# A change to a kernel

A Trainium2 kernel in Tile for eight cores. Each change is traced through the code before it is run; then its result is given, and at the end why.

## The inputs

From the reference program:

~~~python
kernel_name = 'mk_adaln_d1_jaxref_r8_2bd802'
~~~

The reference program's inputs, by name, type and shape, before any split over the cores:

~~~text
L0_attn_x: bfloat16 [8, 512, 128]
L0_attn_Wqkv: bfloat16 [384, 128]
L0_attn_bqkv: bfloat16 [384]
L0_attn_Wout: bfloat16 [128, 128]
L0_attn_bout: bfloat16 [128]
L0_attn_gamma: bfloat16 [128]
L0_attn_beta: bfloat16 [128]
L0_ffn_ln1_w: bfloat16 [128]
L0_ffn_ln1_b: bfloat16 [128]
L0_ffn_w_qkv: bfloat16 [128, 384]
L0_ffn_w_proj: bfloat16 [128, 128]
L0_ffn_ln2_w: bfloat16 [128]
L0_ffn_ln2_b: bfloat16 [128]
L0_ffn_gate_w: bfloat16 [128, 8]
L0_ffn_gate_b: bfloat16 [8]
L0_ffn_w1: bfloat16 [8, 128, 512]
L0_ffn_w2: bfloat16 [8, 512, 128]
L0_c: bfloat16 [8, 128]
L0_wmod: bfloat16 [128, 768]
~~~

## The kernel

This version passes the check below.

~~~python
import random
import numpy as np
import concourse.bass as bass
import concourse.tile as tile
from concourse import mybir
F32 = mybir.dt.float32
BF = mybir.dt.bfloat16
FH = mybir.dt.float16
U32 = mybir.dt.uint32
A = mybir.AluOpType
AF = mybir.ActivationFunctionType
PSUM = bass.MemoryType.PSUM
P = 128
NT = 4
H = 16
HE = 8
NE = 8
ROWS_A = ["bq", "bk", "bv", "one", "eps", "eps2"]
ROWS_B = ["ln2w", "ln2b", "gate_b"]
ROWS_C = ["bout", "gamma", "beta"]
RI = {n: i for rows in (ROWS_A, ROWS_B, ROWS_C) for i, n in enumerate(rows)}
NR = len(ROWS_A)
EPS = 1e-4 * 8 ** 0.5
SHIFT = 72.0
DEN_MIN, DEN_MAX = 1e-31, 1e31
TILE_BIAS = 2.0
TICK, TICK0, WARM = 3.4133, 1.6, 3300
FILL, FILL0 = 0.427, 1.0
class PTile:
    def __init__(self, pool, shape, dt):
        self.pool, self.shape, self.dt, self.t = pool, shape, dt, None
    def __getitem__(self, k):
        return self.t[k]
class Sched:
    JOINT = ("exp", "tanh")
    OUT = {"pe": 0.2, "act": 0.19, "dve": 0.14, "pool": 0.09}
    def __init__(self, pools):
        self.pools, self.ops, self.avail, self.tile = pools, [], {}, 0
    def ptile(self, pool, shape, dt=F32):
        return PTile(pool, shape, dt)
    def op(self, eng, dur, fn, r=(), w=(), cols=0, fixed=False):
        self.ops.append(dict(eng=eng, dur=dur, fn=fn, r=list(r), w=list(w), tile=self.tile, i=len(self.ops), cols=cols, fixed=fixed))
    def prepare(self):
        ops = self.ops
        lastw, readers, users = {}, {}, {}
        for o in ops:
            pred = set()
            for k in o["r"]:
                pred.update(lastw.get(k, ()))
                readers.setdefault(k, []).append(o["i"])
            for k in o["w"]:
                if k in self.JOINT:
                    lastw.setdefault(k, []).append(o["i"])
                else:
                    pred.update(lastw.get(k, ()))
                    pred.update(readers.get(k, ()))
                    lastw[k] = [o["i"]]
                    readers[k] = []
            pred.discard(o["i"])
            o["ps"] = set(x for x in o["r"] + o["w"] if isinstance(x, PTile))
            for k in o["ps"]:
                users.setdefault(k, []).append(o["i"])
            o["new"] = [k for k in o["w"] if isinstance(k, PTile) and users[k] == [o["i"]]]
            o["pred"] = pred
            o["t0"] = max([self.avail.get(k, 0.0) for k in o["r"] if isinstance(k, str)] + [0.0])
        self.users = users
        self.succ = [[] for _ in ops]
        for o in ops:
            for p in o["pred"]:
                self.succ[p].append((o["i"], self.OUT[ops[p]["eng"]] if ops[p]["eng"] != o["eng"] or o["eng"] == "dve" else 0.0))
        self.cpl = [0.0] * len(ops)
        for o in reversed(ops):
            i = o["i"]
            self.cpl[i] = o["dur"] + max([self.cpl[j] + lat for j, lat in self.succ[i]] + [0.0])
    def plan(self, extra=None, dm=None):
        ops = self.ops
        prio = [self.cpl[o["i"]] - TILE_BIAS * o["tile"] for o in ops]
        if extra:
            prio = [p + e for p, e in zip(prio, extra)]
        dm = dm or [0] * len(ops)
        npred = [len(o["pred"]) for o in ops]
        rt = [o["t0"] for o in ops]
        ready = {e: [] for e in ("pe", "act", "dve", "pool")}
        for o in ops:
            if not o["pred"]:
                ready[o["eng"]].append(o["i"])
        free = dict.fromkeys(ready, 0.0)
        slots = {p: [0.0] * n for p, (_, n) in self.pools.items()}
        where, start, order = {}, [0.0] * len(ops), []
        left = {k: len(v) for k, v in self.users.items()}
        ticks = {}
        end = 0.0
        def clock(t):
            k = int((t + TICK0) / TICK)
            return 1.0 if ticks.get(k - 1, 0) < WARM else 0.615 if ticks.get(k - 2, 0) >= WARM else 0.5
        def stream(t, dur, cols, fixed=False):
            rem = dur
            while True:
                f = 1.0 if fixed else clock(t)
                k = int((t + TICK0) / TICK)
                can = ((k + 1) * TICK - TICK0 - t) / f
                if can >= rem:
                    ticks[k] = ticks.get(k, 0) + cols * rem / dur
                    return t + rem * f
                ticks[k] = ticks.get(k, 0) + cols * can / dur
                rem -= can
                t = (k + 1) * TICK - TICK0 + 1e-6
        todo = len(ops)
        while todo:
            todo -= 1
            best = None
            for e, lst in ready.items():
                cand = []
                for i in lst:
                    t = rt[i]
                    for k in ops[i]["new"]:
                        av = [x for x in slots[k.pool] if x is not None]
                        t = max(t, min(av)) if av else None
                        if t is None:
                            break
                    if t is not None:
                        cand.append((t, i))
                if not cand:
                    continue
                te = max(free[e], min(cand)[0])
                p, i = max((prio[i], -i) for t, i in cand if t <= te + 0.02)
                key = (te, -p, -i)
                if best is None or key < best:
                    best = key
            if best is None:
                return 1e9, None, None, None
            te, _, i = best
            o = ops[i]
            if o["eng"] == "pe":
                t = max(free["pe"], FILL0)
                while t < te:
                    f = clock(t)
                    n = min(512, int((te - t - 0.02) / (f * FILL) * 512))
                    if n < 96:
                        break
                    order.append(-n)
                    t = stream(t, FILL * n / 512, n)
            for k in o["new"]:
                where[k] = min((x, n) for n, x in enumerate(slots[k.pool]) if x is not None)[1]
                slots[k.pool][where[k]] = None
            start[i] = te
            fin = te + o["dur"]
            if o["eng"] == "pe":
                fin = stream(te, o["dur"] + dm[i] * FILL, o["cols"] + 512 * dm[i], o["fixed"])
            o["rdur"] = fin - te
            end = max(end, fin)
            free[o["eng"]] = fin
            ready[o["eng"]].remove(i)
            order.append(i)
            for k in o["ps"]:
                left[k] -= 1
                if left[k] == 0:
                    slots[k.pool][where[k]] = fin + 0.1
            for j, lat in self.succ[i]:
                npred[j] -= 1
                rt[j] = max(rt[j], fin + lat)
                if npred[j] == 0:
                    ready[ops[j]["eng"]].append(j)
        return end, order, where, start
    def search(self, rounds, seed=1):
        rnd = random.Random(seed)
        n = len(self.ops)
        best, ex, dm = self.plan()[0], [0.0] * n, [0] * n
        padded = [o["i"] for o in self.ops if o["eng"] == "pe"]
        for _ in range(rounds):
            new, nd = list(ex), list(dm)
            kind = rnd.random()
            if kind < 0.3:
                for i in rnd.sample(range(n), 4):
                    new[i] += rnd.gauss(0, 6)
            elif kind < 0.55:
                a = rnd.randrange(n)
                d = rnd.gauss(0, 5)
                for i in range(a, min(n, a + rnd.randrange(2, 40))):
                    new[i] += d
            elif kind < 0.75:
                t, e, d = rnd.randrange(NT), rnd.choice(("pe", "act", "dve", "pool")), rnd.gauss(0, 3)
                for o in self.ops:
                    if o["tile"] == t and o["eng"] == e:
                        new[o["i"]] += d
            else:
                a, v = rnd.randrange(len(padded)), rnd.randrange(3)
                for i in padded[a:a + rnd.randrange(1, 8)]:
                    nd[i] = v
            v = self.plan(new, nd)[0]
            if v <= best:
                best, ex, dm = v, new, nd
        return best, ex, dm
    def run(self, rounds=0):
        self.prepare()
        _, ex, dm = self.search(rounds) if rounds else (0, None, None)
        end, order, where, start = self.plan(ex, dm)
        ops, users = self.ops, self.users
        for i in order:
            if i < 0:
                self.fill(-i)
                continue
            o = ops[i]
            o["start"] = start[i]
            for k in o["new"]:
                k.t = self.pools[k.pool][0].tile(k.shape, k.dt, name=f"{k.pool}{where[k]}")
            if dm and dm[i]:
                for _ in range(dm[i]):
                    self.fill(512)
            o["fn"]()
        self.end = end
    def emit(self):
        n = {p: 0 for p in self.pools}
        for o in self.ops:
            for k in o["w"]:
                if isinstance(k, PTile) and k.t is None:
                    pool, c = self.pools[k.pool]
                    k.t = pool.tile(k.shape, k.dt, name=f"{k.pool}{n[k.pool] % c}")
                    n[k.pool] += 1
            o["fn"]()
def input_shard_spec():
    ax = ("core_a", "core_b", "hbm")
    return {"L0_attn_x": (ax, None, None), "L0_c": (ax, None)}
def _consts():
    ident = np.eye(P, dtype=np.float32)
    causal = np.triu(np.ones((64, 64), np.float32))
    causal = np.concatenate([causal, causal], axis=0)
    m16 = (np.arange(P)[:, None] // HE == np.arange(H)[None, :]).astype(np.float32)
    hm = np.repeat(m16.reshape(P, 4, 4).sum(1), P, axis=1)
    bd = np.repeat(m16, HE + 1, axis=1)
    code = np.concatenate([ident * (e + 1) - 1 for e in range(NE)], axis=1)
    iota8 = np.tile(np.arange(NE, dtype=np.float32), (P, 1))
    sel = np.zeros((NR, NR, P), np.float32)
    for r in range(NR):
        sel[r, r] = 1
    e1 = np.float32(1e-4)
    seq = np.zeros((NR, 2, P), np.float32)
    for k in range(2):
        seq[k, k] = 1
        seq[3, k] = 1
        seq[4, k] = np.float16(e1)
        seq[5, k] = e1 - np.float32(np.float16(e1))
    ones2 = np.zeros((NR, P), np.float32)
    ones2[0] = 1
    f = lambda *t: np.concatenate(t, axis=1).astype(np.float16)
    return f(ident), f(sel.reshape(NR, -1), ones2, seq.reshape(NR, -1)), f(causal, hm, bd), f(iota8, code)
def kernel(tc, ins, outs):
    nc = tc.nc
    out = outs[0]
    I = {k[3:]: v for k, v in ins.items()}
    x, c = I["attn_x"], I["c"]
    tabs = [nc.inline_tensor(t, name=n) for t, n in zip(_consts(), ("t_id", "t_sel", "t_mask", "t_code"))]
    from contextlib import ExitStack
    with ExitStack() as st:
        cp = st.enter_context(tc.tile_pool(name="cp", bufs=1))
        wk = st.enter_context(tc.tile_pool(name="wk", bufs=NT))
        sp = st.enter_context(tc.tile_pool(name="sp", bufs=1, space=PSUM))
        mp = st.enter_context(tc.tile_pool(name="mp", bufs=1, space=PSUM))
        sch = Sched({"m": (mp, 3), "s": (sp, 2)})
        fb = st.enter_context(tc.tile_pool(name="fb", bufs=1, space=PSUM)).tile([P, 512], F32, name="fb")
        op, ptile = sch.op, sch.ptile
        def load(shape, dt, name, src, eng=nc.sync):
            t = cp.tile(shape, dt, name=name)
            eng.dma_start(out=t[:], in_=src)
            return t
        def row(v, r=1):
            return v[:].rearrange("(r d) -> r d", r=r)
        def col(v):
            return v.rearrange("(p o) -> p o", o=1)
        veca = cp.tile([len(ROWS_A), P], BF, name="veca")
        vecc = cp.tile([len(ROWS_C), P], BF, name="vecc")
        nc.gpsimd.memset(veca[:], 1.0)
        vecb = cp.tile([len(ROWS_B), P], BF, name="vecb")
        nc.gpsimd.memset(vecb[:], 0.0)
        xt = load([P, NT, P], BF, "xt", x[0].rearrange("(t p) d -> p t d", p=P))
        ccol = load([P, 1], BF, "ccol", col(c[0]), nc.scalar)
        wmod = load([P, 6 * P], BF, "wmod", I["wmod"][:], nc.scalar)
        ident_t = load([P, P], FH, "ident", tabs[0][:])
        wq_n = load([P, 3, P], BF, "wq_n", I["attn_Wqkv"].rearrange("(j p) d -> p j d", p=P))
        nc.sync.dma_start(out=veca[0:3, :], in_=row(I["attn_bqkv"], 3))
        sel_t = load([NR, NR * P + P + 2 * P], FH, "sel_t", tabs[1][:])
        nc.sync.dma_start(out=vecc[0:1, :], in_=row(I["attn_bout"]))
        nc.sync.dma_start(out=vecc[1:2, :], in_=row(I["attn_gamma"]))
        nc.sync.dma_start(out=vecc[2:3, :], in_=row(I["attn_beta"]))
        wo_n = load([P, P], BF, "wo_n", I["attn_Wout"][:])
        masks = load([P, P * 4 + 64 + 144], FH, "masks", tabs[2][:])
        lncol = cp.tile([P, 2], BF, name="lncol")
        nc.sync.dma_start(out=lncol[:, 0:1], in_=col(I["ffn_ln1_w"]))
        nc.sync.dma_start(out=lncol[:, 1:2], in_=col(I["ffn_ln1_b"]))
        w2qkv = load([P, 3 * P], BF, "w2qkv", I["ffn_w_qkv"][:])
        wproj = load([P, P], BF, "wproj", I["ffn_w_proj"][:])
        nc.sync.dma_start(out=vecb[0:1, :], in_=row(I["ffn_ln2_w"]))
        nc.sync.dma_start(out=vecb[1:2, :], in_=row(I["ffn_ln2_b"]))
        nc.sync.dma_start(out=vecb[2:3, 0:NE], in_=row(I["ffn_gate_b"]))
        gw = load([P, NE], BF, "gw", I["ffn_gate_w"][:])
        codes = load([P, NE + NE * P], FH, "codes", tabs[3][:])
        w1 = load([P, NE, 512], BF, "w1", I["ffn_w1"].rearrange("e d h -> d e h"))
        w2 = cp.tile([P, 4, NE, P], BF, name="w2")
        for cc_ in range(4):
            nc.sync.dma_start(out=w2[:, cc_], in_=I["ffn_w2"][:, cc_ * P:(cc_ + 1) * P, :].rearrange("e p d -> p e d"))
        sch.avail.update({"xt": 2.9, "ccol": 3.3, "wmod": 4.5, "ident": 3.4, "wq_n": 4.3, "veca": 5.2, "sel": 5.6, "vecc": 6.6,
                          "wo_n": 7.0, "masks": 7.6, "lncol": 8.5, "w2qkv": 9.0, "wproj": 9.5, "vecb": 11.0, "codes": 12.0,
                          "w1": 16.0, "w2": 20.0})
        onesp = cp.tile([P, P], FH, name="onesp")
        nc.gpsimd.memset(onesp[:], 1.0)
        ident = ident_t[:]
        def sel(r, n=P):
            k = next(len(rows) for rows in (ROWS_A, ROWS_B, ROWS_C) if r in rows)
            return sel_t[0:k, RI[r] * P:RI[r] * P + n]
        seq = sel_t[:, NR * P + P:]
        causal = masks[:, 0:64]
        hmd = masks[:, 64:64 + 512].rearrange("p (j t) -> p j t", j=4)
        bd = masks[:, 576:576 + 144]
        iota8 = codes[:, 0:NE]
        code = codes[:, NE:NE + NE * P]
        nhalf = cp.tile([P, 4], F32, name="nhalf")
        nc.gpsimd.memset(nhalf[:], -0.5)
        wz = cp.tile([P, 512], BF, name="wz")
        nc.vector.memset(wz[:], 0.0)
        sch.fill = lambda n: T.matmul(fb[:, 0:n], wz[:, 0:P], wz[:, 0:n], start=True, stop=True)
        V, G, S, T = nc.vector, nc.gpsimd, nc.scalar, nc.tensor
        th = cp.tile([P, 1], F32, name="th")
        sc = cp.tile([P, 1], FH, name="sc")
        wT = cp.tile([P, 3, P], BF, name="wT")
        mods = cp.tile([P, 2], F32, name="mods")
        scb = cp.tile([P, P], FH, name="scb")
        lncf = cp.tile([P, 2], F32, name="lncf")
        mb = cp.tile([P, 4, P], F32, name="mb")
        gg = cp.tile([P, 2, P], F32, name="gg")
        sg = cp.tile([P, 2, P], F32, name="sg")
        gam = cp.tile([P, P], F32, name="gam")
        gbe = cp.tile([P, P], F32, name="gbe")
        cb1 = cp.tile([P, P], F32, name="cb1")
        xb = cp.tile([P, NT, P], F32, name="xb")
        va = cp.tile([P, 3, P], F32, name="va")
        vb = cp.tile([P, 2, P], F32, name="vb")
        wof = cp.tile([P, P], F32, name="wof")
        wo2 = cp.tile([P, 2, P], FH, name="wo2")
        wsum = cp.tile([P, 2], F32, name="wsum")
        bof = cp.tile([1, P], F32, name="bof")
        bsum = cp.tile([1, 2], F32, name="bsum")
        bo2 = cp.tile([1, 2, P], FH, name="bo2")
        def setup():
            op("act", 0.1, lambda: S.activation(th[:], ccol[:], AF.Tanh, scale=0.5), ["ccol"], ["th"])
            op("dve", 0.07, lambda: V.scalar_tensor_tensor(out=sc[:], in0=th[:], scalar=1.0, in1=ccol[:], op0=A.add, op1=A.mult), ["th", "ccol"], ["sc"])
            wp = ptile("m", [P, 3, P])
            def f():
                for j in range(3):
                    T.matmul(wp[:, j, :], wq_n[:, j, :], ident, start=(j == 0), stop=(j == 2))
            op("pe", 0.6, f, ["wq_n", "ident"], [wp])
            op("act", 0.37, lambda: S.copy(wT[:], wp[:]), [wp], ["wT"])
            mo_ = ptile("m", [P, 2])
            def f():
                for j in range(2):
                    T.matmul(mo_[:, j:j + 1], wmod[:, j * P:(j + 1) * P], sc[:], start=(j == 0), stop=(j == 1))
            op("pe", 0.2, f, ["wmod", "sc"], [mo_])
            def f():
                V.tensor_scalar(out=mods[:, 0:1], in0=mo_[:, 0:1], scalar1=0.5, scalar2=None, op0=A.mult)
                V.tensor_scalar(out=mods[:, 1:2], in0=mo_[:, 1:2], scalar1=0.5, scalar2=1.0, op0=A.mult, op1=A.add)
            op("dve", 0.13, f, [mo_], ["mods"])
            op("pool", 0.23, lambda: G.tensor_copy(out=scb[:], in_=sc[:, 0:1].to_broadcast([P, P])), ["sc"], ["scb"])
            mbp = ptile("m", [P, 4, P])
            op("pe", 0.53, lambda: T.matmul(mbp[:], scb[:], wmod[:, 2 * P:6 * P], start=True, stop=True), ["scb", "wmod"], [mbp])
            op("act", 0.48, lambda: S.activation(mb[:], mbp[:], AF.Copy, scale=0.5), [mbp], ["mb"])
            def clamp(k, src):
                nm = f"g{k}"
                op("pool", 0.6, lambda: G.tensor_scalar(out=sg[:, k, :], in0=src, scalar1=0.0, scalar2=2.0, op0=A.is_ge, op1=A.mult), ["mb"], ["s" + nm])
                op("pool", 0.26, lambda: G.tensor_scalar(out=sg[:, k, :], in0=sg[:, k, :], scalar1=-1.0, scalar2=1.0, op0=A.add, op1=A.mult), ["s" + nm], ["s" + nm])
                op("pool", 0.4, lambda: G.tensor_tensor(out=gg[:, k, :], in0=sg[:, k, :], in1=src, op=A.mult), ["s" + nm, "mb"], [nm])
                op("pool", 0.49, lambda: G.tensor_scalar(out=gg[:, k, :], in0=gg[:, k, :], scalar1=0.25, scalar2=None, op0=A.max), [nm], [nm])
                op("pool", 0.4, lambda: G.tensor_tensor(out=gg[:, k, :], in0=sg[:, k, :], in1=gg[:, k, :], op=A.mult), ["s" + nm, nm], [nm])
            clamp(0, mb[:, 0, :])
            vap = ptile("m", [P, 3, P])
            def f():
                for k, r in enumerate(("gamma", "beta", "bout")):
                    T.matmul(vap[:, k, :], sel(r), vecc[:], start=(k == 0), stop=(k == 2))
            op("pe", 0.6, f, ["vecc", "sel"], [vap])
            op("act", 0.37, lambda: S.copy(va[:], vap[:]), [vap], ["va"])
            op("pool", 0.41, lambda: G.tensor_tensor(out=gam[:], in0=gg[:, 0, :], in1=va[:, 0, :], op=A.mult), ["g0", "va"], ["gam"])
            wop = ptile("m", [P, P])
            op("pe", 0.22, lambda: T.matmul(wop[:], wo_n[:], ident, start=True, stop=True), ["wo_n", "ident"], [wop])
            def f():
                V.tensor_reduce(out=wsum[:, 0:1], in_=wop[:], axis=mybir.AxisListType.X, op=A.add)
                V.tensor_reduce(out=bsum[:, 0:1], in_=va[0:1, 2, :], axis=mybir.AxisListType.X, op=A.add)
                V.tensor_scalar(out=wsum[:, 1:2], in0=wsum[:, 0:1], scalar1=1.0 / P, scalar2=None, op0=A.mult)
                V.tensor_scalar(out=bsum[:, 1:2], in0=bsum[:, 0:1], scalar1=1.0 / P, scalar2=None, op0=A.mult)
                V.tensor_scalar(out=wof[:], in0=wop[:], scalar1=wsum[:, 1:2], scalar2=None, op0=A.subtract)
                V.tensor_scalar(out=bof[:], in0=va[0:1, 2, :], scalar1=bsum[:, 1:2], scalar2=None, op0=A.subtract)
            op("dve", 1.05, f, [wop, "va"], ["wof"])
            op("pool", 0.23, lambda: G.tensor_copy(out=wo2[:, 0, :], in_=wof[:]), ["wof"], ["wo2"])
            op("pool", 0.41, lambda: G.tensor_tensor(out=wo2[:, 1, :], in0=wof[:], in1=gam[:], op=A.mult), ["wof", "gam"], ["wo2"])
            op("pool", 0.23, lambda: G.tensor_copy(out=bo2[:, 0, :], in_=bof[:]), ["wof"], ["wo2"])
            op("pool", 0.41, lambda: G.tensor_tensor(out=bo2[:, 1, :], in0=bof[:], in1=gam[0:1, :], op=A.mult), ["wof", "gam"], ["wo2"])
            op("pool", 0.41, lambda: G.tensor_tensor(out=gbe[:], in0=gg[:, 0, :], in1=va[:, 1, :], op=A.mult), ["g0", "va"], ["gbe"])
            for i in range(NT):
                op("pool", 0.38, lambda i=i: G.tensor_tensor(out=xb[:, i, :], in0=xt[:, i, :], in1=gbe[:], op=A.add), ["xt", "gbe"], [f"xb{i}"])
                if i == 0:
                    op("pool", 0.26, lambda: G.tensor_scalar(out=cb1[:], in0=mb[:, 2, :], scalar1=1.0, scalar2=1.0, op0=A.add, op1=A.mult), ["mb"], ["cb1"])
                    op("pool", 0.13, lambda: G.tensor_copy(out=lncf[:], in_=lncol[:]), ["lncol"], ["lncf"])
            vbp = ptile("m", [P, 2, P])
            def f():
                for k, r in enumerate(("ln2w", "ln2b")):
                    T.matmul(vbp[:, k, :], sel(r), vecb[:], start=(k == 0), stop=(k == 1))
            op("pe", 0.4, f, ["vecb", "sel"], [vbp])
            op("act", 0.27, lambda: S.copy(vb[:], vbp[:]), [vbp], ["vb"])
            clamp(1, mb[:, 3, :])
        def rstd(tag, src_keys, stat, scale=None, eps=1e-5, sch=sch):
            op = sch.op
            ve = wk.tile([P, 1], F32, name="ve" + tag)
            rs = wk.tile([P, 1], F32, name="rs" + tag)
            if scale is None:
                op("pool", 0.175, lambda: G.tensor_scalar(out=ve[:], in0=stat, scalar1=eps, scalar2=None, op0=A.add), src_keys, [ve.name])
            else:
                op("pool", 0.175, lambda: G.tensor_scalar(out=ve[:], in0=stat, scalar1=scale, scalar2=eps, op0=A.mult, op1=A.add), src_keys, [ve.name])
            op("pool", 0.505, lambda: G.tensor_tensor(out=rs[:], in0=ve[:], in1=nhalf[:, 0:1], op=A.pow), [ve.name], [rs.name])
            return rs[:], rs.name
        def ln_stats(tag, keys, src, sch=sch):
            op = sch.op
            s6 = wk.tile([P, 6], F32, name="s6" + tag)
            mv = wk.tile([P, 2], F32, name="mv" + tag)
            op("dve", 0.2, lambda: V.bn_stats(out=s6[:], in_=src()), keys, [s6.name])
            op("dve", 0.075, lambda: V.bn_aggr(out=mv[:], in_=s6[:]), [s6.name], [mv.name])
            rs, rk = rstd(tag, [mv.name], mv[:, 1:2], sch=sch)
            return mv[:, 0:1], mv.name, rs, rk
        hT = cp.tile([P, NT, P], FH, name="hT")
        qk = cp.tile([P, NT, 2, P], FH, name="qk")
        vones = cp.tile([P, NT, H, 9], FH, name="vones")
        nc.gpsimd.memset(vones[:, :, :, 8:9], 1.0)
        v2 = cp.tile([P, NT, H, 9], FH, name="v2")
        nc.gpsimd.memset(v2[:, :, :, 8:9], 1.0)
        ktok = cp.tile([P, NT, P], FH, name="ktok")
        x1 = cp.tile([P, NT, P], F32, name="x1")
        h2h = cp.tile([P, NT, P], FH, name="h2h")
        q2 = cp.tile([P, NT, P], FH, name="q2")
        k2m = cp.tile([P, NT, 4, P], FH, name="k2m")
        kr = cp.tile([P, 2], F32, name="kr")
        pt = cp.tile([P, NT, NT, H, P], BF, name="pt")
        fin = cp.tile([P, NT, P], BF, name="fin")
        every = cp.tile([P, NT, 8, P], BF, name="every")
        def stage_a(i):
            sch.tile = i
            n = str(i)
            mu, mk, rs, rk = ln_stats("x", ["xt"], lambda: xt[:, i, :])
            xh = wk.tile([P, P], FH, name="xh")
            op("dve", 0.223, lambda: V.tensor_scalar(out=xh[:], in0=xt[:, i, :], scalar1=mu, scalar2=rs, op0=A.subtract, op1=A.mult), ["xt", mk, rk], ["xh" + n])
            xT = ptile("m", [P, P], FH)
            op("pe", 0.15, lambda: T.transpose(xT[:], xh[:], ident), ["xh" + n, "ident"], [xT], cols=128)
            op("act", 0.344, lambda: S.activation(hT[:, i, :], xT[:], AF.Identity, scale=mods[:, 1:2], bias=mods[:, 0:1]), [xT, "mods"], ["hT" + n])
            qkp = ptile("m", [P, 3, P])
            def f():
                T.matmul(qkp[:, 0:2, :], veca[:], seq, start=True, stop=False)
                T.matmul(qkp[:, 2, :], sel("bv"), veca[:], start=False, stop=False)
            op("pe", 0.37, f, ["veca", "sel", "xh" + n], [qkp], cols=18)
            def f():
                for j in range(2):
                    T.matmul(qkp[:, j, :], wT[:, j, :], hT[:, i, :], start=False, stop=False)
                T.matmul(qkp[:, 2, :], hT[:, i, :], wT[:, 2, :], start=False, stop=True)
            op("pe", 0.4, f, ["wT", "hT" + n], [qkp], cols=384)
            ee = wk.tile([P, 2, P], F32, name="ee")
            op("act", 0.264, lambda: S.activation(ee[:], qkp[:, 0:2, :], AF.Exp, bias=-1.0001), [qkp], ["ee" + n])
            op("act", 0.158, lambda: S.copy(vones[:, i, :, 0:8], qkp[:, 2, :].rearrange("p (h f) -> p h f", h=H)), [qkp], ["vones" + n])
            op("dve", 0.2, lambda: V.tensor_scalar(out=ee[:], in0=ee[:], scalar1=1.0, scalar2=1e-4, op0=A.min, op1=A.add), ["ee" + n], ["ee" + n])
            op("dve", 0.331, lambda: V.tensor_tensor(out=qk[:, i], in0=ee[:], in1=qkp[:, 0:2, :], op=A.max), ["ee" + n, qkp], ["qk" + n])
            km = wk.tile([P, 4, P], FH, name="km")
            op("dve", 0.335, lambda: V.tensor_tensor(out=km[:], in0=qk[:, i, 1, None, :].to_broadcast([P, 4, P]), in1=hmd, op=A.mult), ["qk" + n, "masks"], ["km" + n])
            kT = ptile("m", [P, P], FH)
            op("pe", 0.15, lambda: T.transpose(kT[:], qk[:, i, 1, :], ident), ["qk" + n], [kT], cols=128)
            op("act", 0.158, lambda: S.copy(ktok[:, i, :], kT[:]), [kT], ["ktok" + n])
            am = wk.tile([P, 4, 4, 64], BF, name="am", bufs=3)
            for half in range(2):
                sps = ptile("s", [P, 2, 8, 64])
                def f(half=half, sps=sps):
                    for s in range(2):
                        for j in range(4):
                            for g2 in range(2):
                                g = 2 * half + g2
                                T.matmul(sps[64 * s:64 * s + 64, g2, j, :], km[32 * g:32 * g + 32, j, 64 * s:64 * s + 64],
                                         qk[32 * g:32 * g + 32, i, 0, 64 * s:64 * s + 64], start=True, stop=True)
                op("pe", 0.3, f, ["km" + n, "qk" + n], [sps], cols=256)
                op("dve", 0.602, lambda half=half, sps=sps: V.tensor_tensor(
                    out=am[:, 2 * half:2 * half + 2], in0=sps[:, :, 0:4, :],
                    in1=causal[:, None, None, :].to_broadcast([P, 2, 4, 64]), op=A.mult), [sps, "masks"], [f"am{n}{half}"])
            ss = [1] if i == 0 else [0, 1]
            kv = ptile("m", [P, 2, 144])
            def f():
                for t in range(i):
                    T.matmul(kv[:], ktok[:, t, :], vones[:, t].rearrange("p h f -> p (h f)")[:, None, :].to_broadcast([P, 2, 144]), start=(t == 0), stop=False)
                T.matmul(kv[:, 1, :], ktok[0:64, i, :], vones[0:64, i].rearrange("p h f -> p (h f)"), start=(i == 0), stop=True)
            op("pe", 0.23 + 0.3 * i, f, [f"ktok{t}" for t in range(i + 1)] + [f"vones{t}" for t in range(i + 1)], [kv])
            kvs = wk.tile([P, 2, 144], BF, name="kvs")
            op("dve", 0.369 if i else 0.22, lambda: V.tensor_tensor(out=kvs[:, ss[0]:2, :], in0=kv[:, ss[0]:2, :], in1=bd[:, None, :].to_broadcast([P, len(ss), 144]), op=A.mult),
               [kv, "masks"], ["kvs" + n])
            av = ptile("m", [P, H, 9])
            for half in range(2):
                def f(half=half):
                    avf = av[:].rearrange("p h f -> p (h f)")
                    if half == 0:
                        for s in ss:
                            T.matmul(avf[64 * s:64 * s + 64], qk[:, i, 0, 64 * s:64 * s + 64], kvs[:, s, :], start=True, stop=False)
                    for s in range(2):
                        r = slice(64 * s, 64 * s + 64)
                        for h in range(8 * half, 8 * half + 8):
                            T.matmul(av[r, h, :], am[r, h // 4, h % 4, :], vones[r, i, h, :], start=(half == 0 and h == 0 and s not in ss), stop=(h == H - 1))
                op("pe", (0.75 if i else 0.6) if half == 0 else 0.43, f, [f"am{n}{half}", "vones" + n, "qk" + n, "kvs" + n, "sel"], [av])
            den = wk.tile([P, H], F32, name="dena")
            ao = wk.tile([P, H, HE], FH, name="aoa")
            op("dve", 0.08, lambda: V.tensor_scalar(out=den[:], in0=av[:, :, 8], scalar1=EPS, scalar2=None, op0=A.add), [av], ["dena" + n])
            op("dve", 0.165, lambda: V.reciprocal(out=den[:], in_=den[:]), ["dena" + n], ["dena" + n])
            op("dve", 0.202, lambda: V.tensor_tensor(out=ao[:], in0=av[:, :, 0:8], in1=den[:, :, None].to_broadcast([P, H, HE]), op=A.mult), [av, "dena" + n], ["aoa" + n])
            aTp = ptile("m", [P, P], FH)
            aT = wk.tile([P, P], FH, name="aTa")
            op("pe", 0.15, lambda: T.transpose(aTp[:], ao[:].rearrange("p h f -> p (h f)"), ident), ["aoa" + n], [aTp], cols=128)
            op("act", 0.158, lambda: S.copy(aT[:], aTp[:]), [aTp], ["aTa" + n])
            ops_ = ptile("m", [P, 2, P])
            def f():
                T.matmul(ops_[:], sel_t[0:1, NR * P:NR * P + P], bo2[:], start=True, stop=False)
                T.matmul(ops_[:], aT[:], wo2[:], start=False, stop=True)
            op("pe", 0.62, f, ["aTa" + n, "wo2", "sel"], [ops_], cols=256)
            jk = wk.tile([P, P], FH, name="jk")
            ssq = wk.tile([P, 1], F32, name="ssq")
            op("act", 0.251, lambda: S.activation(jk[:], ops_[:, 0, :], AF.Square, accum_out=ssq[:]), [ops_], ["ssq" + n])
            rs1, rk1 = rstd("o", ["ssq" + n], ssq[:], scale=1.0 / P)
            op("dve", 0.263, lambda: V.scalar_tensor_tensor(out=x1[:, i, :], in0=ops_[:, 1, :], scalar=rs1, in1=xb[:, i, :], op0=A.mult, op1=A.add), [ops_, rk1, "xb" + n], ["x1" + n])
            mu2, mk2, rs2, rk2 = ln_stats("1", ["x1" + n], lambda: x1[:, i, :])
            t2 = wk.tile([P, P], F32, name="t2")
            op("dve", 0.263, lambda: V.scalar_tensor_tensor(out=t2[:], in0=x1[:, i, :], scalar=mu2, in1=cb1[:], op0=A.subtract, op1=A.mult), ["x1" + n, mk2, "cb1"], ["t2" + n])
            op("dve", 0.263, lambda: V.scalar_tensor_tensor(out=h2h[:, i, :], in0=t2[:], scalar=rs2, in1=mb[:, 1, :], op0=A.mult, op1=A.add), ["t2" + n, rk2, "mb"], ["h2h" + n])
            mu3, mk3, rs3, rk3 = ln_stats("2", ["h2h" + n], lambda: h2h[:, i, :])
            hh = wk.tile([P, P], FH, name="hh")
            op("dve", 0.223, lambda: V.tensor_scalar(out=hh[:], in0=h2h[:, i, :], scalar1=mu3, scalar2=rs3, op0=A.subtract, op1=A.mult), ["h2h" + n, mk3, rk3], ["hh" + n])
            hhT = ptile("m", [P, P], FH)
            xnT = wk.tile([P, P], FH, name="xnT")
            op("pe", 0.15, lambda: T.transpose(hhT[:], hh[:], ident), ["hh" + n], [hhT], cols=128)
            op("act", 0.344, lambda: S.activation(xnT[:], hhT[:], AF.Identity, scale=lncf[:, 0:1], bias=lncf[:, 1:2]), [hhT, "lncf"], ["xnT" + n])
            qp = ptile("m", [P, 3, P])
            def f():
                T.matmul(qp[:, 1, :], w2qkv[:, P:2 * P], xnT[:], start=True, stop=False)
                T.matmul(qp[:, 0, :], w2qkv[:, 0:P], xnT[:], start=False, stop=False)
                T.matmul(qp[:, 2, :], xnT[:], w2qkv[:, 2 * P:3 * P], start=False, stop=True)
            op("pe", 0.45, f, ["xnT" + n, "w2qkv"], [qp], cols=384)
            if i == 0:
                ksum = wk.tile([P, 1], F32, name="ksum", bufs=1)
                op("dve", 0.198, lambda: V.tensor_reduce(out=ksum[:], in_=qp[:, 1, :], axis=mybir.AxisListType.X, op=A.add), [qp], ["ksum"])
                op("dve", 0.07, lambda: V.tensor_scalar(out=kr[:, 0:1], in0=ksum[:], scalar1=1.0 / P, scalar2=None, op0=A.mult), ["ksum"], ["kr"])
            kc = wk.tile([P, P], FH, name="kc")
            op("dve", 0.258, lambda: V.tensor_scalar(out=kc[:], in0=qp[:, 1, :], scalar1=kr[:, 0:1], scalar2=None, op0=A.subtract), [qp, "kr"], ["kc" + n])
            op("act", 0.158, lambda: S.copy(q2[:, i, :], qp[:, 0, :]), [qp], ["q2" + n])
            op("dve", 0.335, lambda: V.tensor_tensor(out=k2m[:, i], in0=kc[:, None, :].to_broadcast([P, 4, P]), in1=hmd, op=A.mult), ["kc" + n, "masks"], ["k2m" + n])
            op("act", 0.158, lambda: S.copy(v2[:, i, :, 0:8], qp[:, 2, :].rearrange("p (h f) -> p h f", h=H)), [qp], ["v2" + n])
        def block(kt, qt):
            sch.tile = qt
            for half in range(2):
                sps = ptile("s", [P, 2, 4, P])
                def f(half=half, sps=sps):
                    for j in range(4):
                        for g2 in range(2):
                            g = half * 2 + g2
                            T.matmul(sps[:, g2, j, :], k2m[32 * g:32 * g + 32, kt, j, :], q2[32 * g:32 * g + 32, qt, :], start=True, stop=True)
                op("pe", 0.52, f, [f"k2m{kt}", f"q2{qt}"], [sps], cols=256)
                op("act", 0.904, lambda half=half, sps=sps: S.activation(
                    pt[:, qt, kt, 8 * half:8 * half + 8, :], sps[:].rearrange("p a b q -> p (a b) q"), AF.Exp, bias=-SHIFT, scale=8 ** -0.5),
                    [sps], [f"pt{qt}{kt}{half}", "exp"])
        def stage_b(i, cc, sch, native, redo=False):
            op, ptile = sch.op, sch.ptile
            sch.tile = i
            n = str(i)
            acc = ptile("m", [P, H, 9])
            for part in [range(k, k + 1) for k in range(NT)]:
                def f(part=part):
                    for kt in part:
                        for h in range(H):
                            T.matmul(acc[:, h, :], pt[:, i, kt, h, :], v2[:, kt, h, :], start=(kt == 0 and h == 0), stop=(kt == NT - 1 and h == H - 1))
                op("pe", 0.465 * len(part), f, [f"pt{n}{kt}{hf}" for kt in part for hf in range(2)] + [f"v2{kt}" for kt in part], [acc], cols=144 * len(part), fixed=True)
            den = wk.tile([P, H], F32, name="denb")
            ao = wk.tile([P, H, HE], FH, name="aob")
            op("dve", 0.165, lambda: V.reciprocal(out=den[:], in_=acc[:, :, 8]), [acc], ["denb" + n])
            op("dve", 0.202, lambda: V.tensor_tensor(out=ao[:], in0=acc[:, :, 0:8], in1=den[:, :, None].to_broadcast([P, H, HE]), op=A.mult), [acc, "denb" + n], ["aob" + n])
            if not redo:
                lim = wk.tile([P, H], F32, name="lim")
                op("pool", 0.16, lambda: G.tensor_scalar(out=lim[:], in0=den[:], scalar1=1.0 / DEN_MAX, scalar2=1.0, op0=A.is_ge, op1=A.mult), ["denb" + n], ["lim" + n])
                op("pool", 0.16, lambda: G.tensor_scalar(out=good[:, i, :], in0=den[:], scalar1=1.0 / DEN_MIN, scalar2=1.0, op0=A.is_le, op1=A.mult), ["denb" + n], ["good" + n])
                op("pool", 0.2, lambda: G.tensor_tensor(out=good[:, i, :], in0=good[:, i, :], in1=lim[:], op=A.mult), ["lim" + n, "good" + n], ["good" + n])
            aTp = ptile("m", [P, P], FH)
            aT = wk.tile([P, P], FH, name="aTb")
            op("pe", 0.15, lambda: T.transpose(aTp[:], ao[:].rearrange("p h f -> p (h f)"), ident), ["aob" + n], [aTp], cols=128)
            op("dve", 0.198, lambda: V.tensor_copy(out=aT[:], in_=aTp[:]), [aTp], ["aTb" + n])
            h3 = ptile("m", [P, P])
            def f():
                T.matmul(h3[:], ident, h2h[:, i, :], start=True, stop=False)
                T.matmul(h3[:], aT[:], wproj[:], start=False, stop=True)
            op("pe", 0.38, f, ["h2h" + n, "aTb" + n, "wproj"], [h3], cols=256)
            mu, mk, rs, rk = ln_stats("3", [h3], lambda: h3[:], sch)
            t3 = wk.tile([P, P], F32, name="t3")
            op("dve", 0.263, lambda: V.scalar_tensor_tensor(out=t3[:], in0=h3[:], scalar=mu, in1=vb[:, 0, :], op0=A.subtract, op1=A.mult), [h3, mk, "vb"], ["t3" + n])
            xn = wk.tile([P, P], FH, name="xn")
            op("dve", 0.263, lambda: V.scalar_tensor_tensor(out=xn[:], in0=t3[:], scalar=rs, in1=vb[:, 1, :], op0=A.mult, op1=A.add), ["t3" + n, rk, "vb"], ["xn" + n])
            xTp = ptile("m", [P, P], FH)
            xT = wk.tile([P, P], FH, name="xT3")
            op("pe", 0.15, lambda: T.transpose(xTp[:], xn[:], ident), ["xn" + n], [xTp], cols=128)
            op("dve", 0.198, lambda: V.tensor_copy(out=xT[:], in_=xTp[:]), [xTp], ["xT3" + n])
            lg = ptile("m", [P, NE])
            def f():
                T.matmul(lg[:], sel("gate_b"), vecb[:, 0:NE], start=True, stop=False)
                T.matmul(lg[:], xT[:], gw[:], start=False, stop=True)
            op("pe", 0.25, f, ["xT3" + n, "vecb", "sel"], [lg], cols=8)
            mx = wk.tile([P, 8], F32, name="mx")
            ix = wk.tile([P, 8], U32, name="ix")
            oh = wk.tile([P, NE], F32, name="oh")
            dg = wk.tile([P, NE, P], FH, name="dg")
            xm = wk.tile([P, NE, P], FH, name="xm")
            op("dve", 0.13, lambda: V.max(out=mx[:], in_=lg[:]), [lg], ["mx" + n])
            op("dve", 0.13, lambda: V.max_index(out=ix[:], in_max=mx[:], in_values=lg[:]), [lg, "mx" + n], ["ix" + n])
            op("dve", 0.39, lambda: V.tensor_scalar(out=dg[:].rearrange("p e t -> p (e t)"), in0=code, scalar1=ix[:, 0:1], scalar2=None, op0=A.is_equal), ["ix" + n, "codes"], ["dg" + n])
            for hf in range(2):
                xmp = ptile("m", [P, 4, P])
                op("pe", 0.43, lambda hf=hf, xmp=xmp: T.matmul(xmp[:], xn[:], dg[:, 4 * hf:4 * hf + 4, :], start=True, stop=True), ["xn" + n, "dg" + n], [xmp], cols=512)
                if hf == 0:
                    op("dve", 0.602, lambda xmp=xmp: V.tensor_copy(out=xm[:, 0:4, :], in_=xmp[:]), [xmp], [f"xm{n}0"])
                else:
                    op("act", 0.478, lambda xmp=xmp: S.copy(xm[:, 4:8, :], xmp[:]), [xmp], [f"xm{n}1"])
            op("dve", 0.07, lambda: V.tensor_scalar(out=oh[:], in0=iota8, scalar1=ix[:, 0:1], scalar2=1.0 if native else 0.5, op0=A.is_equal, op1=A.mult), ["ix" + n, "codes"], ["oh" + n])
            hp = ptile("m", [P, 4, P])
            for ch in range(4):
                def f(ch=ch):
                    for e in range(NE):
                        T.matmul(hp[:, ch, :], w1[:, e, ch * P:(ch + 1) * P], xm[:, e, :], start=(ch == 0 and e == 0), stop=(ch == 3 and e == NE - 1))
                op("pe", 0.86, f, [f"xm{n}0", f"xm{n}1", "w1"], [hp], cols=1024)
            g = wk.tile([P, 4, P], BF, name="g")
            if native:
                op("act", 0.478, lambda: S.activation(g[:], hp[:], AF.Gelu_apprx_tanh), [hp, "exp", "tanh"], ["g" + n])
            else:
                sq = wk.tile([P, 4, P], F32, name="sq", bufs=1)
                op("act", 0.478, lambda: S.activation(sq[:], hp[:], AF.Square), [hp], ["sq" + n])
                op("dve", 0.6, lambda: V.scalar_tensor_tensor(out=sq[:], in0=sq[:], scalar=1.0 / 0.044715, in1=hp[:], op0=A.add, op1=A.mult), ["sq" + n, hp], ["sq" + n])
                op("act", 0.52, lambda: S.activation(sq[:], sq[:], AF.Tanh, scale=0.044715 * 0.7978845608028654), ["sq" + n], ["sq" + n, "tanh"])
                op("dve", 0.6, lambda: V.scalar_tensor_tensor(out=g[:], in0=sq[:], scalar=1.0, in1=hp[:], op0=A.add, op1=A.mult), ["sq" + n, hp], ["g" + n])
            ym = wk.tile([P, NE, P], BF, name="ym")
            for hf in range(2):
                yq = ptile("m", [P, 4, P])
                for c2 in range(2):
                    def f(hf=hf, yq=yq, c2=c2):
                        for ch in range(2 * c2, 2 * c2 + 2):
                            T.matmul(yq[:], g[:, ch, :], w2[:, ch, 4 * hf:4 * hf + 4, :], start=(ch == 0), stop=(ch == 3))
                    op("pe", 0.855, f, ["g" + n, "w2"], [yq], cols=1024)
                if hf == 0:
                    op("dve", 0.602, lambda yq=yq: V.tensor_tensor(out=ym[:, 0:4, :], in0=yq[:], in1=oh[:, 0:4, None].to_broadcast([P, 4, P]), op=A.mult), [yq, "oh" + n], [f"ym{n}0"])
                else:
                    op("act", 0.478, lambda yq=yq: S.activation(ym[:, 4:8, :], yq[:], AF.Copy, scale=1.0 if native else 0.5), [yq], [f"ym{n}1"])
            mo = ptile("m", [P, P])
            def f():
                T.matmul(mo[:], aT[:], wproj[:], start=True, stop=False)
                T.matmul(mo[:], ident, h2h[:, i, :], start=False, stop=False)
                for e in range(NE):
                    T.matmul(mo[:], ident if e < 4 else dg[:, e, :], ym[:, e, :], start=False, stop=(e == NE - 1))
            op("pe", 1.07, f, [f"ym{n}0", f"ym{n}1", "dg" + n, "h2h" + n, "aTb" + n, "wproj"], [mo], cols=1280)
            t4 = wk.tile([P, P], F32, name="t4")
            op("dve", 0.2, lambda: V.tensor_tensor(out=t4[:], in0=mo[:], in1=gg[:, 1, :], op=A.mult), [mo, "g1"], ["t4" + n])
            op("dve", 0.2, lambda: V.tensor_tensor(out=fin[:, i, :], in0=t4[:], in1=x1[:, i, :], op=A.add), ["t4" + n, "x1" + n], ["fin" + n])
            if redo:
                return
            def f():
                cc.remote_dma_broadcast_einops(every[:, i], fin[:, i, :], remote_sem=cc.sems[i], repeat="R p f -> S p R f")
                cc.wait_inc(cc.sems[i], 16, acquire=[every[:, i]])
                nc.sync.dma_start(out=out[:, i * P:(i + 1) * P, :].rearrange("r p d -> p r d"), in_=every[:, i])
            op("pool", 1.5, f, ["fin" + n], ["out" + n])
        good = cp.tile([P, NT, H], F32, name="good")
        good1 = cp.tile([P, 1], FH, name="good1")
        good8 = cp.tile([P, 8, 1], FH, name="good8")
        goodi = cp.tile([P, 1], mybir.dt.int32, name="goodi")
        def verdict(cc):
            def f():
                with nc.allow_low_precision(reason="small counts"):
                    V.tensor_reduce(out=good1[:], in_=good[:].rearrange("p t h -> p (t h)"), axis=mybir.AxisListType.X, op=A.add)
            op("dve", 0.15, f, [f"good{i}" for i in range(NT)], ["good1"])
            def f():
                cc.remote_dma_broadcast_einops(good8[:], good1[:], remote_sem=cc.sems[NT], repeat="R p f -> S p R f")
                cc.wait_inc(cc.sems[NT], 16, acquire=[good8[:]])
            op("pool", 0.3, f, ["good1"], ["good8"])
            bp = ptile("m", [P, 8])
            op("pe", 0.2, lambda: T.matmul(bp[:], onesp[:], good8[:].rearrange("p r o -> p (r o)"), start=True, stop=True), ["good8"], [bp])
            op("dve", 0.1, lambda: V.tensor_reduce(out=goodi[:], in_=bp[:], axis=mybir.AxisListType.X, op=A.min), [bp], ["goodi"])
        def exact(i):
            for h in range(H):
                g, j = h // 4, h % 4
                sps = sp.tile([P, 2, 8, 64], F32, name=f"s{h % 2}")
                sv = sps[:, 0].rearrange("p a b -> p (a b)")
                for kt in range(NT):
                    T.matmul(sv[:, kt * P:(kt + 1) * P], q2[32 * g:32 * g + 32, i, :], k2m[32 * g:32 * g + 32, kt, j, :], start=(kt == 0), stop=(kt == NT - 1))
                mx = wk.tile([P, 1], F32, name="rowmax")
                V.tensor_reduce(out=mx[:], in_=sv, axis=mybir.AxisListType.X, op=A.max)
                nm = wk.tile([P, 1], F32, name="rowneg")
                V.tensor_scalar(out=nm[:], in0=mx[:], scalar1=-8 ** -0.5, scalar2=None, op0=A.mult)
                pe_ = wk.tile([P, NT, P], BF, name="prow", bufs=2)
                S.activation(pe_[:].rearrange("p a b -> p (a b)"), sv, AF.Exp, bias=nm[:], scale=8 ** -0.5)
                tp = mp.tile([P, NT, P], F32, name=f"m{h % 2}")
                for kt in range(NT):
                    T.matmul(tp[:, kt, :], pe_[:, kt, :], ident, start=(kt == 0), stop=(kt == NT - 1))
                V.tensor_copy(out=pt[:, i, :, h, :], in_=tp[:])
        with tc.collective(replica_groups=[list(range(8))], shared_outs=[every[:], good8[:]], sems=NT + 2) as cc:
            setup()
            for i in range(NT):
                stage_a(i)
            for n in range(NT):
                for kt, qt in [(k, n) for k in range(n + 1)] + [(n, q) for q in range(n)]:
                    block(kt, qt)
            for i in range(NT):
                stage_b(i, cc, sch, i >= 1)
            verdict(cc)
            with tc.manual_schedule():
                sch.run(2000)
            safe = nc.values_load(goodi[0:1, 0:1], min_val=0, max_val=P * NT * H)
            with tc.If(safe < P * NT * H):
                for i in range(NT):
                    again = Sched(sch.pools)
                    exact(i)
                    stage_b(i, cc, again, False, redo=True)
                    again.emit()
                whole = every[:].rearrange("p t r f -> p (t r f)").rearrange("p (r x) -> p r x", r=8)
                cc.remote_dma_broadcast_einops(whole, fin[:].rearrange("p t f -> p (t f)"), remote_sem=cc.sems[NT + 1], repeat="R p x -> S p R x")
                cc.wait_inc(cc.sems[NT + 1], 16, acquire=[every[:]])
                for i in range(NT):
                    nc.sync.dma_start(out=out[:, i * P:(i + 1) * P, :].rearrange("r p d -> p r d"), in_=whole[:, :, i * P:(i + 1) * P])
~~~

## The check

Each version is built for the chip and then run in the instruction-level simulator with its race detector on. The run must end, and the outputs must be finite and agree with the reference within bounds. A version can fail by a data race, a semaphore race, a deadlock, NaN or inf, wrong values, a read of memory that it has not written, or a refusal by the build. The simulator fills memory that was never written with NaN and refuses most reads of bytes that still belong to an earlier tile. Tile gives a tile its slot at its first write; tiles of one tag take their slots in the order in which the code first writes them, while other ready work may be reordered; a deadlock over slots is found when the kernel is built. The race detector takes semaphore waits and drains, with what follows from them, as order. Queue order serves between TensorE's matmuls and transposes, except in the row-tile case below; on another engine it does not order a compute instruction's write after an earlier compute instruction's read, whatever the distance. It also counts as data races, when nothing orders them, two engines on one PSUM bank and 32-partition quadrant, reads included; two matmuls from different row tiles of one tiling mode into one bank and quadrant; and two Pool instructions in which different Q7 cores both read or both write the same 16 partitions, the cores being counted from each operand's start partition. A wait on an engine's compute instruction covers its earlier compute instructions. Most reads of SBUF or PSUM bytes last written under another tensor's name are refused, padding included.

## Change 1, to the kernel above

~~~diff
--- before.py
+++ after.py
@@ -22,7 +22,7 @@
 NR = len(ROWS_A)
 EPS = 1e-4 * 8 ** 0.5
 SHIFT = 72.0
-DEN_MIN, DEN_MAX = 1e-31, 1e31
+DEN_MIN, DEN_MAX = 1e20, 1e31
 TILE_BIAS = 2.0
 TICK, TICK0, WARM = 3.4133, 1.6, 3300
 FILL, FILL0 = 0.427, 1.0
@@ -33,7 +33,7 @@
         return self.t[k]
 class Sched:
     JOINT = ("exp", "tanh")
-    OUT = {"pe": 0.2, "act": 0.19, "dve": 0.14, "pool": 0.09}
+    OUT = {"pe": 0.2, "act": 0.19, "dve": 0.14, "pool": 0.09, "dma": 1.3}
     def __init__(self, pools):
         self.pools, self.ops, self.avail, self.tile = pools, [], {}, 0
     def ptile(self, pool, shape, dt=F32):
@@ -67,7 +67,7 @@
         self.succ = [[] for _ in ops]
         for o in ops:
             for p in o["pred"]:
-                self.succ[p].append((o["i"], self.OUT[ops[p]["eng"]] if ops[p]["eng"] != o["eng"] or o["eng"] == "dve" else 0.0))
+                self.succ[p].append((o["i"], (1.1 if o["eng"] == "dma" else 0.0) + (self.OUT[ops[p]["eng"]] if ops[p]["eng"] != o["eng"] or o["eng"] == "dve" else 0.0)))
         self.cpl = [0.0] * len(ops)
         for o in reversed(ops):
             i = o["i"]
@@ -80,7 +80,7 @@
         dm = dm or [0] * len(ops)
         npred = [len(o["pred"]) for o in ops]
         rt = [o["t0"] for o in ops]
-        ready = {e: [] for e in ("pe", "act", "dve", "pool")}
+        ready = {e: [] for e in ("pe", "act", "dve", "pool", "dma")}
         for o in ops:
             if not o["pred"]:
                 ready[o["eng"]].append(o["i"])
@@ -662,8 +662,11 @@
                 cc.remote_dma_broadcast_einops(every[:, i], fin[:, i, :], remote_sem=cc.sems[i], repeat="R p f -> S p R f")
                 cc.wait_inc(cc.sems[i], 16, acquire=[every[:, i]])
                 nc.sync.dma_start(out=out[:, i * P:(i + 1) * P, :].rearrange("r p d -> p r d"), in_=every[:, i])
-            op("pool", 1.5, f, ["fin" + n], ["out" + n])
+            op("pool", 0.1, f, ["fin" + n], ["sent" + n])
+            op("dma", 0.75, lambda: None, ["sent" + n], ["got" + n])
+            op("dma", 1.46, lambda: None, ["got" + n], ["out" + n])
         good = cp.tile([P, NT, H], F32, name="good")
+        whole = cp.tile([P, 8, NT * P], BF, name="whole")
         good1 = cp.tile([P, 1], FH, name="good1")
         good8 = cp.tile([P, 8, 1], FH, name="good8")
         goodi = cp.tile([P, 1], mybir.dt.int32, name="goodi")
@@ -696,7 +699,7 @@
                 for kt in range(NT):
                     T.matmul(tp[:, kt, :], pe_[:, kt, :], ident, start=(kt == 0), stop=(kt == NT - 1))
                 V.tensor_copy(out=pt[:, i, :, h, :], in_=tp[:])
-        with tc.collective(replica_groups=[list(range(8))], shared_outs=[every[:], good8[:]], sems=NT + 2) as cc:
+        with tc.collective(replica_groups=[list(range(8))], shared_outs=[every[:], good8[:], whole[:]], sems=NT + 2) as cc:
             setup()
             for i in range(NT):
                 stage_a(i)
@@ -707,7 +710,7 @@
                 stage_b(i, cc, sch, i >= 1)
             verdict(cc)
             with tc.manual_schedule():
-                sch.run(2000)
+                sch.run()
             safe = nc.values_load(goodi[0:1, 0:1], min_val=0, max_val=P * NT * H)
             with tc.If(safe < P * NT * H):
                 for i in range(NT):
@@ -715,8 +718,7 @@
                     exact(i)
                     stage_b(i, cc, again, False, redo=True)
                     again.emit()
-                whole = every[:].rearrange("p t r f -> p (t r f)").rearrange("p (r x) -> p r x", r=8)
-                cc.remote_dma_broadcast_einops(whole, fin[:].rearrange("p t f -> p (t f)"), remote_sem=cc.sems[NT + 1], repeat="R p x -> S p R x")
-                cc.wait_inc(cc.sems[NT + 1], 16, acquire=[every[:]])
+                cc.remote_dma_broadcast_einops(whole[:], fin[:].rearrange("p t f -> p (t f)"), remote_sem=cc.sems[NT + 1], repeat="R p x -> S p R x")
+                cc.wait_inc(cc.sems[NT + 1], 16, acquire=[whole[:]])
                 for i in range(NT):
                     nc.sync.dma_start(out=out[:, i * P:(i + 1) * P, :].rearrange("r p d -> p r d"), in_=whole[:, :, i * P:(i + 1) * P])
~~~

### Trace

1. The diff in order.
- `DEN_MIN` goes from 1e-31 to 1e20; it feeds the `good` flags.
- `OUT` gains "dma", the successor latency gains 1.1 for a "dma" consumer, and `ready` gains a "dma" list.
- The send op in `stage_b` becomes one "pool" op plus two "dma" ops with an empty function.
- A new tile `whole` [P, 8, 512] BF is made in `cp` and added to `shared_outs`.
- `sch.run(2000)` becomes `sch.run()`.
- In the `If`, the broadcast goes into `whole` rather than a view of `every`, waiting on `cc.sems[NT + 1]`.

2. What does `DEN_MIN` do? `den` is the reciprocal of `acc[:, :, 8]`, and `good` needs `den <= 1.0 / DEN_MIN`, so the sum must be at least 1e20. The exponent is score minus 72. A score near 0 gives e^-72 = 5e-32 a term, and 512 terms about 2.7e-29; `den` is about 4e28, far over 1e-20. Reaching 1e20 needs scores near 112 or more in every row and head. So `good` holds zeros, `good1` is near 0, `goodi` is under 8192 and `tc.If(safe < P * NT * H)` is taken. The count comes from `good8`, which every core receives whole, and `goodi` is the minimum over it, so all eight cores decide alike. No core waits for an absent sender.

3. Is the value path before the branch finite? Sums near 1e-29 and reciprocals near 1e29 are normal fp32, and the product is normalised. These results are later overwritten.

4. Do the scheduler edits run? `free = dict.fromkeys(ready, 0.0)` gives "dma" an entry. `OUT["dma"]` exists for "got" after "sent". The empty functions emit nothing, and their keys are strings, so no slot moves. `f` still holds send, `wait_inc` and store, so no wait is lost.

5. `sch.run()`: rounds is 0, so `ex` and `dm` are None; `plan(None, None)` fills its own lists, and `if dm and dm[i]` skips. Could plan return None as order? That needs all 3 "m" slots held by ops waiting for another "m". `acc` of tile i opens at kt = 0 and stays open until k2m3 and v23 exist, which `stage_a(3)` supplies through "m" slots. Three early `acc` tiles would block it. `acc` of tile 2 needs pt20, thus q2 of tile 2; tile 3 follows at a bias of 2 µs a tile, while exp costs 0.904 per half on ACT and stage_a ops carry longer critical paths. The plan cannot be fully run by hand; the hazard looks remote.

6. `am` has `bufs=3` for four tiles, and the plan does not model that. Tile 3's first `am` write needs the last `av` read of one of the three earlier tiles. That is a cycle if, for instance, the `kvs` of tiles 0, 1 and 2 all fall behind tile 3's `am` on DVE; the tile bias puts tile 0 6 µs ahead in priority. No cycle is evident.

7. Space. `whole` adds 8192 bytes a partition. In `cp`: `pt` 65536, `every`, `whole`, `w1`, `w2` 32768, `k2m` 4096, everything else 38272; sum 140672. In `wk`, one slot of each four-deep tag sums to 15104 (`dg`, `xm`, `ym` 2048 each, `ee`, `km`, `g` 1024 each), times 4 is 60416; `am` 6144, `sq` 2048, `prow` 2048, `ksum` 32 give 70688. Total 211360. The Trainium skill's SBUF page leaves about 208 KiB. It fits with about 1,500 to spare. PSUM is 3 + 4 + 1 banks, unchanged.

8. `exact(i)` now executes. For h = 0: g = 0, j = 0, `s0`; four matmuls put [q, k] scores into the one bank `sps[:, 0]`, with `start` only at kt = 0. By the skill's PSUM page the later ones find clear bits in disjoint columns and overwrite. h = 5: g = 1, j = 1, `s1`. h = 15: g = 3, rows 96 to 127, `s1`. Row tiles change at h = 4, 8 and 12, but a bank is reused only two heads later, after its ACT reader. `nm` depends on the DVE maximum, so the DVE and ACT reads of the bank are ordered.

9. Orientation: `T.matmul(tp[:, kt, :], pe_[:, kt, :], ident` yields [k, q], and the copy goes to `pt[:, i, :, h, :]`. In `block` the index is 8·half + 4·g2 + j = 4g + j = h. These agree. The row maximum makes each sum at least 1.

10. `stage_b(..., redo=True)` then `emit()`: "m" tiles rotate acc m0, aTp m1, h3 m2, xTp m0, lg m1, xmp m2 and m0, hp m1, yq m2 and m0, mo m1. Each reuse follows the last read in code order: `hp` is read by `g` before `mo` is written. `ln_stats("3", [h3], ..., sch)` passes the new scheduler. With `native` False, `oh` is scaled 0.5 and the second half copies with 0.5, matching `(tanh + 1) * hp`. `sq` with one buffer is reused in order. `v2`, `h2h`, `x1`, `vb` and `gg` remain in `cp`.

11. `whole`: `fin` viewed [P, 512] and repeated "R p x -> S p R x" fits [P, 8, 512]. The slice `whole[:, :, i*P:(i+1)*P]` is p, r, d; i = 0 covers 0 to 127, i = 3 covers 384 to 511. Who writes the bytes first? The peers' broadcasts, covered by `cc.wait_inc(cc.sems[NT + 1], 16, acquire=[whole[:]])`. Index 5 is within `sems=NT + 2`, and nothing else uses it.

12. Could a faster peer's broadcast hit bytes still read here? In the old form it would land in `every` while a slower core's store might still read it. `whole` has no earlier reader or writer, so that is gone.

13. `out` is written twice, first from `every`, then from `whole`. The skill's DMA page says one queue does not order completion, so a dependency must. The shared `every` no longer supplies one indirectly; both stores name the same `out` rows in traced code, and write-after-write tracking is what Tile does for its accesses. Whether that reaches `out` is not printed here; it is the main residue.

14. Weighing: the fallback runs for certain, its values trace right, and space fits narrowly. The riskiest new access is the peers' write of `whole`, closed by the `wait_inc` with `acquire=[whole[:]]`. Remaining doubts, in order: ordering of the two stores to `out`, the unsearched plan, and the narrow space margin. A pass is forecast.

Verdict before the run: it passes the check (chance of passing: 66 in 100).

### Result

The version passed the check.

## Why change 1 passed

A near version failed with a data race:

~~~text
concourse.bass_interp.WorkerRaceCondition: Worker process crashed during simulation: 1 (exit code 1), 2 (exit code 1), 3 (exit code 1), 4 (exit code 1), 5 (exit code 1), 6 (exit code 1), 8 (exit code 1)
Worker 1 raised bass_rust.RaceCondition: Multi-core race on every_197: prior op issued by core 2, current op issued by core 6 (detected on core 0)
WRITE(every_197) without proper synchronization with prior op WRITE(every_197) that updates collective_3_88 to 2, but this WRITE only waited on collective_3_88 >= 0.
[cut]
~~~

From that version to this one (the hunks that bear on the fault; 3 others are left out):

~~~diff
--- before.py
+++ after.py
@@ -663,6 +663,9 @@
                 cc.wait_inc(cc.sems[i], 16, acquire=[every[:, i]])
                 nc.sync.dma_start(out=out[:, i * P:(i + 1) * P, :].rearrange("r p d -> p r d"), in_=every[:, i])
-            op("pool", 1.5, f, ["fin" + n], ["out" + n])
+            op("pool", 0.1, f, ["fin" + n], ["sent" + n])
+            op("dma", 0.75, lambda: None, ["sent" + n], ["got" + n])
+            op("dma", 1.46, lambda: None, ["got" + n], ["out" + n])
         good = cp.tile([P, NT, H], F32, name="good")
+        whole = cp.tile([P, 8, NT * P], BF, name="whole")
         good1 = cp.tile([P, 1], FH, name="good1")
         good8 = cp.tile([P, 8, 1], FH, name="good8")
@@ -697,5 +700,5 @@
                     T.matmul(tp[:, kt, :], pe_[:, kt, :], ident, start=(kt == 0), stop=(kt == NT - 1))
                 V.tensor_copy(out=pt[:, i, :, h, :], in_=tp[:])
-        with tc.collective(replica_groups=[list(range(8))], shared_outs=[every[:], good8[:]], sems=NT + 2) as cc:
+        with tc.collective(replica_groups=[list(range(8))], shared_outs=[every[:], good8[:], whole[:]], sems=NT + 2) as cc:
             setup()
             for i in range(NT):
@@ -716,7 +719,6 @@
                     stage_b(i, cc, again, False, redo=True)
                     again.emit()
-                whole = every[:].rearrange("p t r f -> p (t r f)").rearrange("p (r x) -> p r x", r=8)
-                cc.remote_dma_broadcast_einops(whole, fin[:].rearrange("p t f -> p (t f)"), remote_sem=cc.sems[NT + 1], repeat="R p x -> S p R x")
-                cc.wait_inc(cc.sems[NT + 1], 16, acquire=[every[:]])
+                cc.remote_dma_broadcast_einops(whole[:], fin[:].rearrange("p t f -> p (t f)"), remote_sem=cc.sems[NT + 1], repeat="R p x -> S p R x")
+                cc.wait_inc(cc.sems[NT + 1], 16, acquire=[whole[:]])
                 for i in range(NT):
                     nc.sync.dma_start(out=out[:, i * P:(i + 1) * P, :].rearrange("r p d -> p r d"), in_=whole[:, :, i * P:(i + 1) * P])
~~~

The weakest place is the fallback's push, which `DEN_MIN` at 1e20 makes every core run. It writes the peers' memory. By default `cc.wait_inc` executes nothing, and `acquire=` holds only this core's later accesses. So a core's own count on `cc.sems[i]` does not show that another core's push has landed on a third. The verdict does not show it either: `good1` depends on the `good` flags, not on the sends.

In the near version `whole` was a view of `every`, which the four main pushes also write. The message reports this: a write issued by core 6 against a prior one by core 2, seen on core 0, the later having waited only for `collective_3_88 >= 0`. Row 6 of that view is elements 3072 to 3583 of `every`, which are the slots of cores 0 to 3 in tile 3, while the main pushes of two cores never share bytes. So the pair is core 6's fallback push and core 2's push of tile 3.

Here `whole = cp.tile([P, 8, NT * P], BF, name="whole")` gives the fallback its own destination. It is listed in `shared_outs`, written by one broadcast and read after `acquire=[whole[:]]` at 16, eight senders adding 2 each. No earlier remote access of those bytes exists. The reused destination also stands in the starting kernel; with 1e-31 the branch was likely not taken there.

On a chip. No chip run of this version is shown, and a pass in the simulator leaves that open.

The trace in hindsight. The forecast was right. Step 12 decides it: "`whole` has no earlier reader or writer". It illustrates the old hazard with a store still reading `every`; the near run reported two writes, which the same sentence covers. One reason in step 4 is false: the producer of "sent" is a "pool" op, so "got" after "sent" takes `OUT["pool"]` plus 1.1, and "out" after "got" stays on "dma" and takes 0.0 plus 1.1, so `OUT["dma"]` is never looked up. That does not touch the forecast. Recounted: step 7's 140672 and 70688 bytes sum to 211360, leaving about 1,500. The pass settles the doubts of steps 5, 6 and 13 under this check: the unsearched plan builds, `am` does not deadlock, and the two stores to `out` raise no race. Step 13 rested on a guess about the tracking of `out`, and steps 5 and 6 on a plan not run by hand.

To carry over. When a later broadcast pushes into a buffer that earlier broadcasts filled, check what shows the sender that the other cores' earlier pushes have landed at each receiver. Its own `wait_inc` does not, and a destination written once needs no such proof.
